# A change to a kernel

A Trainium2 kernel in raw Bass. Each change is traced through the code before it is run; then its result is given, and at the end why.

## The inputs

The reference program's inputs, by name, type and shape:

~~~text
L0_attn_a_x: float32 [4, 1024, 128]
L0_attn_a_v_w: float32 [128, 128]
L0_attn_a_v_b: float32 [128]
L0_attn_a_out_w: float32 [128, 128]
L0_attn_a_out_b: float32 [128]
L0_attn_a_qmod_w: float32 [128, 16]
L0_attn_a_qmod_b: float32 [16]
L0_attn_a_kmod_w: float32 [128, 16]
L0_attn_a_kmod_b: float32 [16]
L0_attn_a_gate_w: float32 [128, 256]
L0_attn_a_gate_b: float32 [256]
L0_attn_a_mod_w: float32 [128, 128]
L0_attn_a_mod_b: float32 [128]
L0_attn_a_mod_basis: float32 [8, 16, 16]
L0_attn_a_freqs: float32 [16, 16, 8, 2]
L0_attn_a_amps: float32 [16, 16, 8]
L0_attn_a_phases: float32 [16, 16, 8]
L0_attn_a_cq_w: float32 [128, 128]
L0_attn_a_ck_w: float32 [128, 128]
L0_attn_a_ffn_w1: float32 [128, 512]
L0_attn_a_ffn_b1: float32 [512]
L0_attn_a_ffn_w2: float32 [512, 128]
L0_attn_a_ffn_b2: float32 [128]
L0_attn_a_ln1_g: float32 [128]
L0_attn_a_ln1_b: float32 [128]
L0_attn_a_ln2_g: float32 [128]
L0_attn_a_ln2_b: float32 [128]
L0_attn_b_W_qkv: float32 [128, 3072]
L0_attn_b_W_f: float32 [64, 64]
L0_attn_b_b_f: float32 [64]
L0_attn_b_W_out: float32 [1024, 128]
L0_attn_b_b_out: float32 [128]
L0_ffn_gate_w: float32 [8, 128]
L0_ffn_lb_bias: float32 [8]
L0_ffn_w1: float32 [8, 128, 128]
L0_ffn_w2: float32 [8, 128, 128]
L0_ffn_cfc: float32 [128, 128]
L0_ffn_cproj: float32 [128, 128]
L1_attn_a_W_DQ: float32 [128, 32]
L1_attn_a_W_UQ: float32 [32, 128]
L1_attn_a_W_QR: float32 [32, 64]
L1_attn_a_W_DKV: float32 [128, 32]
L1_attn_a_W_UK: float32 [32, 128]
L1_attn_a_W_UV: float32 [32, 128]
L1_attn_a_W_KR: float32 [128, 4]
L1_attn_a_W_O: float32 [128, 128]
L1_attn_b_Wq: float32 [128, 1024]
L1_attn_b_Wkv: float32 [128, 128]
L1_attn_b_Wout: float32 [1024, 128]
L1_attn_b_bout: float32 [128]
L1_attn_b_rel_emb: float32 [32, 16]
L1_ffn_gate_w: float32 [8, 128]
L1_ffn_gate_b: float32 [8]
L1_ffn_rms_w: float32 [8]
L1_ffn_w1: float32 [8, 128, 256]
L1_ffn_b1: float32 [8, 256]
L1_ffn_w2: float32 [8, 256, 128]
L1_ffn_b2: float32 [8, 128]
~~~

## The kernel

This version passes the check below. Parts that the changes do not touch are left out, as marked.

~~~python
import math
from contextlib import ExitStack
import concourse.bass as bass
from concourse import mybir
F32 = mybir.dt.float32
BF16 = mybir.dt.bfloat16
I32 = mybir.dt.int32
ALU = mybir.AluOpType
ACT = mybir.ActivationFunctionType
AX = mybir.AxisListType
BATCH, SEQ, DIM = 4, 1024, 128
TOKENS = BATCH * SEQ
P = 128
GROUP_BLOCKS = 4
GROUP = GROUP_BLOCKS * P
# ... lines 16 to 20 left out
        self.eng, self.sem, self.per_turn, self.base, self.k = eng, sem, per_turn, turn * per_turn, 0
# ... lines 22 to 27 left out
def bcast(ap, n):
    return ap.unsqueeze(2).broadcast_to([ap.shape[0], ap.shape[1], n])
# ... lines 30 to 34 left out
    def sem(name):
        taken.append(nc.alloc_semaphore(f"{tag}_{name}"))
        return taken[-1]
# ... lines 38 to 68 left out
LN_STEPS = 6
# ... lines 70 to 76 left out
def load_l0_ffn(sp, D, C):
    E = 8
    for dst, src in ((C["l0_w1"][:, 0:E, :], D["L0_ffn_w1T"].rearrange("e d h -> d e h")), (C["l0_w1"][:, E, :], D["L0_ffn_cfcT"]),
                     (C["l0_w2"][:, 0:E, :], D["L0_ffn_w2T"].rearrange("e h d -> h e d")), (C["l0_w2"][:, E, :], D["L0_ffn_cprojT"]),
                     (C["l0_gw"][:], D["L0_ffn_gate_wT"]), (C["l0_lb"][:], D["L0_ffn_lb_bias"].broadcast_to([P, E])),
                     (C["l0_rank"][:], D["rank"].broadcast_to([P, E]))):
        sp.dma_start(dst, src).then_inc(C["ffn_in"], 16)
def load_l1_ffn(sp, D, C):
    E = 8
    for dst, src in ((C["l1_w1"][:], D["L1_ffn_w1"].rearrange("e d h -> d e h")),
                     (C["l1_w2"][:], D["L1_ffn_w2"].rearrange("t p d -> p t d")),
                     (C["l1_b1"][:], D["L1_ffn_b1"]), (C["l1_gw"][:], D["L1_ffn_gate_wT"]),
                     (C["l1_gb"][:], D["L1_ffn_gate_b"].broadcast_to([P, E])), (C["l1_rw"][:], D["L1_ffn_rms_w"].broadcast_to([P, E]))):
        sp.dma_start(dst, src).then_inc(C["ffn1_in"], 16)
def l1_ffn(nc, D, x, C, tag, out=None):
    E, H = 8, 256
    HT = E * H // P
    RMS_EPS = 1.1920928955078125e-07
    LAG, RING = 2, 4
    with ExitStack() as ctx:
# ... lines 97 to 100 left out
        sem = semaphores(nc, ctx, tag)
# ... lines 102 to 107 left out
        lg = sb("lg", [P, GROUP_BLOCKS, E])
        lq = sb("lq", [P, GROUP_BLOCKS, E])
# ... lines 110 to 118 left out
        xn_ready, xT_done, xt_ready, lg_done = sem("xn_ready"), sem("xT_done"), sem("xt_ready"), sem("lg_done")
# ... lines 120 to 122 left out
        G_STEPS = 15
        block = ctx.enter_context(nc.Block())
        @block.sync
        def _(sp):
            sp.dma_start(b2[:], D["L1_ffn_b2"].unsqueeze(0).broadcast_to([P, 8, DIM])).then_inc(b2_in, 16)
            if out is not None:
# ... lines 129 to 137 left out
        def _(dve):
# ... lines 139 to 145 left out
            def gate(gn):
                steps = Steps(dve, g_step, G_STEPS, gn)
                dve.wait_ge(lg_done, gn + 1)
                steps.done(nc.vector.tensor_tensor(lg[:], pG[:, 0:GROUP_BLOCKS * E].rearrange("p (k e) -> p k e", e=E),
                                                   gb[:].unsqueeze(1).broadcast_to([P, GROUP_BLOCKS, E]), ALU.add))
                steps.done(nc.vector.tensor_tensor(lq[:], lg[:], lg[:], ALU.mult))
                steps.done(nc.vector.tensor_reduce(tt[:], lq[:], AX.X, ALU.add))
                nc.vector.tensor_scalar(ms[:], tt[:], 1.0 / E, RMS_EPS, ALU.mult, ALU.add).then_inc(g_ms, 1)
# ... lines 154 to 158 left out
                steps.done(nc.vector.tensor_tensor(lg[:], lg[:], bcast(rr[:], E), ALU.mult))
                steps.done(nc.vector.tensor_tensor(lg[:], lg[:], rw[:].unsqueeze(1).broadcast_to([P, GROUP_BLOCKS, E]), ALU.mult))
                steps.done(nc.vector.tensor_reduce(tt[:], lg[:], AX.X, ALU.max))
                nc.vector.tensor_tensor(lg[:], lg[:], bcast(tt[:], E), ALU.subtract).then_inc(g_scores, 1)
# ... lines 163 to 169 left out
            def finish(g):
# ... lines 171 to 173 left out
                nc.vector.tensor_tensor(upd[:], pY[g % 2][:].rearrange("p (k d) -> p k d", d=DIM),
                                        b2s[:].unsqueeze(1).broadcast_to([P, GROUP_BLOCKS, DIM]), ALU.add).then_inc(x_step, 1)
# ... lines 176 to 196 left out
        def _(act):
            def to_xt(gn):
                act.wait_ge(xT_done, gn + 1)
                nc.scalar.activation(xt[:, gn % 2, :], pT[:], ACT.Copy).then_inc(xt_ready, 1)
# ... lines 201 to 203 left out
            to_xt(0)
            act.wait_ge(C["ffn1_in"], L1_LOADS * 16)
            for g in range(GROUPS):
                for f in range(HT):
                    n = g * HT + f
                    act.wait_ge(h_done, n + 1)
                    if n >= RING:
                        act.wait_ge(hT_used, n - RING + 1)
                    nc.scalar.activation(hT[:, n % RING, :], pH[n % RING][:], ACT.Gelu, bias=b1[:, f:f + 1]).then_inc(hT_ready, 1)
                    if g == 0 and f == 0:
                        gate_exp(0)
                    if g + 1 < GROUPS:
                        if f == 9:
                            to_xt(g + 1)
                        if f == 15:
                            gate_exp(g + 1)
        @block.tensor
        def _(pe):
            def transposes(gn):
                pe.wait_ge(xn_ready, gn + 1)
                for k in range(GROUP_BLOCKS):
                    ins = nc.tensor.transpose(pT[:, k * P:(k + 1) * P], xn[:, k, :], C["ident"][:])
                ins.then_inc(xT_done, 1)
            def logits(gn):
                pe.wait_ge(xt_ready, gn + 1)
                if gn:
                    pe.wait_ge(g_step, gn * G_STEPS)
                for k in range(GROUP_BLOCKS):
                    ins = nc.tensor.matmul(pG[:, k * E:(k + 1) * E], xt[:, gn % 2, k * P:(k + 1) * P], gw[:],
                                           start=True, stop=True)
                ins.then_inc(lg_done, 1)
            def up(n):
                if n >= RING:
                    pe.wait_ge(hT_ready, n - RING + 1)
                nc.tensor.matmul(pH[n % RING][:], w1[:, n % HT, :], xt[:, n // HT % 2, :], start=True, stop=True).then_inc(h_done, 1)
            def down(n):
                g, f = n // HT, n % HT
                if f == 0 and g >= 2:
                    pe.wait_ge(x_step, g - 1)
                pe.wait_ge(hT_ready, n + 1)
                for k in range(GROUP_BLOCKS):
                    ins = nc.tensor.matmul(pY[g % 2][:, k * P:(k + 1) * P], hT[:, n % RING, k * P:(k + 1) * P], w2[:, f, :],
                                           start=(f == 0 and k == 0), stop=(f == HT - 1), skip_group_check=True)
                ins.then_inc(hT_used, 1)
            transposes(0)
            pe.wait_ge(C["ffn1_in"], L1_LOADS * 16)
            logits(0)
            for n in range(GROUPS * HT):
                g, f = n // HT, n % HT
                up(n)
                if n >= LAG:
                    down(n - LAG)
                if g + 1 < GROUPS:
                    if f == 7:
                        transposes(g + 1)
                    if f == 10:
                        logits(g + 1)
            for n in range(GROUPS * HT - LAG, GROUPS * HT):
                down(n)
def l0_ffn(nc, D, x, C, tag, we_dram, ahead=None):
    E = 8
    HT = E + 1
    RING, LAG, XR = 4, 3, 3
    N = GROUPS * HT
    with ExitStack() as ctx:
        def sb(name, shape, dt=F32):
            return ctx.enter_context(nc.sbuf_tensor(f"{tag}_{name}", shape, dt))
        def pb(name, shape, dt=F32):
            return ctx.enter_context(nc.psum_tensor(f"{tag}_{name}", shape, dt))
        sem = semaphores(nc, ctx, tag)
        S = ln_scratch(sb)
        w1, w2, gw, lb, rank = (C[n] for n in ("l0_w1", "l0_w2", "l0_gw", "l0_lb", "l0_rank"))
        xn = sb("xn", [P, 2, GROUP_BLOCKS, DIM])
        xt = sb("xt", [P, XR, GROUP])
        rT = sb("rT", [P, RING, GROUP])
        hT = sb("hT", [P, RING, GROUP])
        G8 = [P, GROUP_BLOCKS, E]
        lg, sc, eq, sel1, sel2, sg, we = (sb(n, G8) for n in ("lg", "sc", "eq", "sel1", "sel2", "sg", "we"))
        mx, den = sb("mx", [P, GROUP_BLOCKS]), sb("den", [P, GROUP_BLOCKS])
        weT = sb("weT", [E, 2, GROUP])
        wB = sb("wB", [P, 2, E, GROUP])
        pH = [pb(f"pH{i}", [P, GROUP]) for i in range(RING)]
        pY = [pb(f"pY{i}", [P, GROUP]) for i in range(2)]
        pT, pG = pb("pT", [P, GROUP]), pb("pG", [P, GROUP])
        ln_step, ln_ve, ln_rough = sem("ln_step"), sem("ln_ve"), sem("ln_rough")
# ... lines 289 to 302 stand in the diff
                sp.dma_start(we_dram[par], weT[:, par, :]).then_inc(we_out[par], 16)
# ... lines 304 to 310 stand in the diff
                pool.wait_ge(ln_ve, gn + 1)
                nc.gpsimd.tensor_tensor(S["y"][:], S["ve"][:], C["mhalf"][:, 0:GROUP_BLOCKS], ALU.pow).then_inc(ln_rough, 1)
        @block.vector
        def _(dve):
            def src(gn):
                return lambda k: x[:, (gn + 1) * GROUP_BLOCKS + k, :]
            def ln_first(steps, gn):
                for k in range(GROUP_BLOCKS):
                    ins = nc.vector.bn_stats(S["st"][:, k, :], src(gn)(k))
                steps.done(ins)
                ln_variance(nc, S, steps, ln_ve)
            def ln_second(steps, gn):
                ln_newton(nc, dve, S, steps, ln_rough, gn + 1)
                if gn >= 2:
                    dve.wait_ge(xT_done, gn - 1)
                ln_apply(nc, src(gn), xn[:, gn % 2], S).then_inc(xn_ready, 1)
                steps.close()
            def spread(t):
                return t[:].unsqueeze(1).broadcast_to(G8)
            def best(steps, sel):
                steps.done(nc.vector.tensor_reduce(mx[:], sc[:], AX.X, ALU.max))
                steps.done(nc.vector.tensor_tensor(eq[:], sc[:], bcast(mx[:], E), ALU.is_ge))
                steps.done(nc.vector.tensor_tensor(eq[:], eq[:], spread(rank), ALU.mult))
                steps.done(nc.vector.tensor_reduce(mx[:], eq[:], AX.X, ALU.max))
                steps.done(nc.vector.tensor_tensor(sel[:], eq[:], bcast(mx[:], E), ALU.is_equal))
            def gate_first(steps, gn):
                dve.wait_ge(lg_done, gn + 1)
                nc.vector.tensor_copy(lg[:], pG[:, 0:GROUP_BLOCKS * E].rearrange("p (k e) -> p k e", e=E)).then_inc(lg_ready, 1)
                dve.wait_ge(lg_ready, gn + 1)
                steps.done(nc.vector.tensor_tensor(sc[:], lg[:], spread(lb), ALU.add))
                best(steps, sel1)
            def gate_second(steps):
                steps.done(nc.vector.scalar_tensor_tensor(sc[:], sel1[:], -3e38, sc[:], ALU.mult, ALU.add))
                best(steps, sel2)
            def gate_weights(steps, gn):
                steps.done(nc.vector.tensor_tensor(sel1[:], sel1[:], sel2[:], ALU.add))
                dve.wait_ge(sg_ready, gn + 1)
                steps.done(nc.vector.tensor_tensor(sg[:], sg[:], sel1[:], ALU.mult))
                steps.done(nc.vector.tensor_reduce(den[:], sg[:], AX.X, ALU.add))
                steps.done(nc.vector.tensor_scalar(den[:], den[:], 1e-6, None, ALU.add))
                steps.done(nc.vector.reciprocal(mx[:], den[:]))
                if gn:
                    dve.wait_ge(we_done, gn)
                steps.done(nc.vector.tensor_tensor(we[:], sg[:], bcast(mx[:], E), ALU.mult))
                steps.close()
# ... lines 356 to 363 stand in the diff
            def finish(g):
                dve.wait_ge(hT_used, (g + 1) * HT)
                xs = x[:, (g + 1) * GROUP_BLOCKS:(g + 2) * GROUP_BLOCKS, :]
                nc.vector.tensor_tensor(xs, xs, pY[g % 2][:].rearrange("p (k d) -> p k d", d=DIM), ALU.add).then_inc(x_done, 1)
            lns, gs = ([Steps(dve, step, n, gn) for gn in (0, 1)] for step, n in ((ln_step, LN_STEPS), (g_step, G_STEPS)))
            ln_first(lns[0], 0)
# ... lines 370 to 378 stand in the diff
            for g in range(GROUPS):
                more = g + 2 < GROUPS
                lns, gs = Steps(dve, ln_step, LN_STEPS, g + 2), Steps(dve, g_step, G_STEPS, g + 2)
                if more:
                    ln_first(lns, g + 2)
                weigh(g, 0)
                if more:
                    ln_second(lns, g + 2)
                weigh(g, 1)
                weigh(g, 2)
                if g:
                    finish(g - 1)
                weigh(g, 3)
                weigh(g, 4)
                if more:
                    gate_first(gs, g + 2)
                weigh(g, 5)
                if more:
                    gate_second(gs)
                weigh(g, 6)
                if more:
                    gate_weights(gs, g + 2)
                weigh(g, 7)
            finish(GROUPS - 1)
        @block.scalar
        def _(act):
            def to_xt(gn):
                act.wait_ge(xT_done, gn + 1)
                nc.scalar.activation(xt[:, gn % XR, :], pT[:], ACT.Copy).then_inc(xt_ready, 1)
            def gate_sigmoid(gn):
                act.wait_ge(lg_ready, gn + 1)
                nc.scalar.activation(sg[:], lg[:], ACT.Sigmoid).then_inc(sg_ready, 1)
            def to_weT(gn):
                act.wait_ge(we_done, gn + 1)
                if gn >= 2:
                    act.wait_ge(we_out[gn % 2], 16 * (gn // 2))
                nc.scalar.activation(weT[:, gn % 2, :], pT[0:E, :], ACT.Copy).then_inc(weT_ready, 1)
            def relu(n):
                act.wait_ge(h_done, n + 1)
                if n >= RING:
                    g, f = (n - RING) // HT, (n - RING) % HT
                    act.wait_ge(wb_used, g * E + min(f + 1, E))
                nc.scalar.activation(rT[:, n % RING, :], pH[n % RING][:], ACT.Relu).then_inc(r_ready, 1)
            def square(n):
                act.wait_ge(r_ready, n + 1)
                to = rT
                if n % HT == E:
                    to = hT
# ... lines 427 to 440 stand in the diff
                g, f = n // HT, n % HT
                if f == (1 if g else 4) and g + 1 < GROUPS:
                    to_weT(g + 1)
                square(n)
                if g + 2 < GROUPS:
                    if f == (4 if g else 6):
                        to_xt(g + 2)
                    if f == (6 if g else 7):
                        gate_sigmoid(g + 2)
        @block.tensor
# ... lines 451 to 459 stand in the diff
                ins.then_inc(xT_done, 1)
            def logits(gn):
                pe.wait_ge(xt_ready, gn + 1)
                if gn:
                    pe.wait_ge(lg_ready, gn)
                for k in range(GROUP_BLOCKS):
                    ins = nc.tensor.matmul(pG[:, k * E:(k + 1) * E], xt[:, gn % XR, k * P:(k + 1) * P], gw[:],
                                           start=True, stop=True)
# ... lines 468 to 479 stand in the diff
            def up(n):
                if n >= RING:
                    pe.wait_ge(r_ready, n - RING + 1)
                nc.tensor.matmul(pH[n % RING][:], w1[:, n % HT, :], xt[:, n // HT % XR, :], start=True, stop=True).then_inc(h_done, 1)
            def down(n):
                g, f = n // HT, n % HT
                if f == 0 and g >= 2:
                    pe.wait_ge(x_done, g - 1)
                if f < E:
                    pe.wait_ge(wb_used, g * E + f + 1)
                else:
                    pe.wait_ge(s_ready, (g + 1) * HT)
                for k in range(GROUP_BLOCKS):
                    ins = nc.tensor.matmul(pY[g % 2][:, k * P:(k + 1) * P], hT[:, n % RING, k * P:(k + 1) * P], w2[:, f, :],
                                           start=(f == 0 and k == 0), stop=(f == HT - 1), skip_group_check=True)
                ins.then_inc(hT_used, 1)
# ... lines 496 to 507 stand in the diff
                if n == 4:
                    weights_T(1)
                down(n - LAG)
                if g >= 1 and f == 1 and g + 1 < GROUPS:
                    weights_T(g + 1)
                if g + 2 < GROUPS:
                    if f == (3 if g else 5):
                        transposes(g + 2)
                    if f == (5 if g else 7):
                        logits(g + 2)
            for n in range(N - LAG, N):
                down(n)
def l0_attn_b(nc, D, x, C, W, tag):
    HEADS, HD = 16, 64
    INNER = HEADS * HD
    PAIRS = HEADS // 2
    TB = SEQ // P
    RING = 4
    HALVES = SEQ // GROUP
    with ExitStack() as ctx:
        def sb(name, shape, dt=F32):
            return ctx.enter_context(nc.sbuf_tensor(f"{tag}_{name}", shape, dt))
        def pb(name, shape, dt=F32):
            return ctx.enter_context(nc.psum_tensor(f"{tag}_{name}", shape, dt))
        sem = semaphores(nc, ctx, tag)
        S = ln_scratch(sb)
        wq, wk = sb("wq", [P, INNER]), sb("wk", [P, INNER])
        wvo = sb("wvo", [P, HEADS, DIM])
        ones, eps = sb("ones", [P, 1]), sb("eps", [P, 1])
        xn = sb("xn", [P, 2, GROUP_BLOCKS, DIM])
        xt = sb("xt", [P, 2, GROUP])
        qT = sb("qT", [P, PAIRS, SEQ])
        kr = sb("kr", [P, RING, INNER])
        ksum = sb("ksum", [P, INNER])
        ksd = sb("ksd", [P, PAIRS, 32])
        gS = sb("gS", [P, INNER])
        mS = sb("mS", [P, PAIRS, DIM])
        dn = sb("dn", [P, 2, GROUP])
        cT = sb("cT", [P, PAIRS, GROUP])
        pA = [pb(f"pA{i}", [P, GROUP]) for i in range(RING)]
        pG = [pb(f"pG{i}", [P, GROUP]) for i in range(2)]
        pY, pT = pb("pY", [P, GROUP]), pb("pT", [P, GROUP])
        y_bank = (pY, pT)
        setup, folded, qk_folded, vo_folded = sem("setup"), sem("folded"), sem("qk_folded"), sem("vo_folded")
        ln_step, ln_ve, ln_rough = sem("ln_step"), sem("ln_ve"), sem("ln_rough")
        xn_ready, xT_done, xt_ready, biased = sem("xn_ready"), sem("xT_done"), sem("xt_ready"), sem("biased")
        k_done, k_raw, k_ready, k_summed = sem("k_done"), sem("k_raw"), sem("k_ready"), sem("k_summed")
        q_done, q_used = sem("q_done"), sem("q_used")
        g_done, g_ready, m_done, m_ready = sem("g_done"), sem("g_ready"), sem("m_done"), sem("m_ready")
        ks_done, ksd_ready, nd_done, dn_ready, r_ready = (sem(n) for n in
                                                         ("ks_done", "ksd_ready", "nd_done", "dn_ready", "r_ready"))
        bc_done, c_ready, down_done, x_done = sem("bc_done"), sem("c_ready"), sem("down_done"), sem("x_done")
        block = ctx.enter_context(nc.Block())
        @block.gpsimd
        def _(pool):
            nc.gpsimd.memset(ksd[:], 0.0).then_inc(setup, 1)
            nc.gpsimd.memset(ones[:], 1.0).then_inc(setup, 1)
            nc.gpsimd.memset(eps[:], 1e-6).then_inc(setup, 1)
            def powers(gn):
                pool.wait_ge(ln_ve, gn + 1)
                nc.gpsimd.tensor_tensor(S["y"][:], S["ve"][:], C["mhalf"][:, 0:GROUP_BLOCKS], ALU.pow).then_inc(ln_rough, 1)
            def add_bias(gn):
                pool.wait_ge(xn_ready, gn + 1)
                xs = x[:, (gn + 1) * GROUP_BLOCKS:(gn + 2) * GROUP_BLOCKS, :]
                bo = W["bo"][:].unsqueeze(1).broadcast_to([P, GROUP_BLOCKS, DIM])
                nc.gpsimd.tensor_tensor(xs, xs, bo, ALU.add).then_inc(biased, 1)
            def add_keys(b, tb):
                pool.wait_ge(k_ready, b * 2 * TB + 2 * tb + 2)
                if tb == 1:
                    if b:
                        pool.wait_ge(ks_done, b)
                    nc.gpsimd.tensor_tensor(ksum[:], kr[:, 0, :], kr[:, 1, :], ALU.add).then_inc(k_summed, 2)
                else:
                    pool.wait_ge(k_summed, b * TB + tb)
                    nc.gpsimd.tensor_tensor(ksum[:], ksum[:], kr[:, tb % RING, :], ALU.add).then_inc(k_summed, 1)
            powers(0)
            powers(1)
            pool.wait_ge(C["l0b_in"], 16 * L0B_LOADS)
            for b in range(BATCH):
                for tb in range(1, TB):
# ... lines 588 to 677 left out
        def _(act):
            def to_xt(gn):
                act.wait_ge(xT_done, gn + 1)
                nc.scalar.activation(xt[:, gn % 2, :], pT[:], ACT.Copy).then_inc(xt_ready, 1)
# ... lines 682 to 700 left out
            to_xt(0)
            to_xt(1)
            for b in range(BATCH):
# ... lines 704 to 708 left out
                if b < BATCH - 1:
                    to_xt(2 * b + 2)
# ... lines 711 to 716 left out
                if b < BATCH - 1:
                    to_xt(2 * b + 3)
        @block.tensor
        def _(pe):
            def transposes(gn):
# ... lines 722 to 724 left out
                if gn:
                    pe.wait_ge(xt_ready, gn)
# ... lines 727 to 730 left out
            def keys(b, tb):
                if tb % GROUP_BLOCKS == 0:
                    pe.wait_ge(xt_ready, 2 * b + tb // GROUP_BLOCKS + 1)
                for i in range(2):
                    if tb >= 2:
                        pe.wait_ge(k_raw, b * 2 * TB + 2 * (tb - 2) + i + 1)
                    elif b:
# ... lines 738 to 812 left out
            for b in range(BATCH):
# ... lines 814 to 834 left out
                for half in range(HALVES):
                    for t in range(4):
                        spread(b, half, t)
                    if half:
                        pe.wait_ge(xt_ready, min(2 * b + 4, GROUPS))
# ... lines 840 to 846 left out
def load_l0_attn_b(sp, D, C, W):
    for dst, src in ((W["wf"][:], D["L0_attn_b_W_f"]),
# ... lines 849 to 851 left out
                     (W["bo"][:], D["L0_attn_b_b_out"].broadcast_to([P, DIM])),
                     (W["bf"][:], D["L0_attn_b_b_f2"]),
                     (W["bfr"][:].rearrange("p (a d) -> p a d", d=64), D["L0_attn_b_b_f"].unsqueeze(1).broadcast_to([P, 8, 64])),
# ... lines 855 to 857 left out
def send_parts(sp, dram, b, rows, part, par, cols, repeat, sent):
    for p, (pos, n) in enumerate(RUNS):
        src = part[rows, par, p:p + 1, :].broadcast_to([rows.stop - rows.start, n, GROUP]) if repeat else part[rows, par, 0:n, :]
# ... lines 861 to 871 left out
def attention_two_pass(nc, C, D, tag, qs, ks, qd, kd, qm, km, table, rows, v_all, cx, den, mask):
# ... lines 873 to 894 left out
    with ExitStack() as ctx:
# ... lines 896 to 899 left out
        sem = semaphores(nc, ctx, tag)
# ... lines 901 to 966 left out
        def table_of(eng, n, src):
# ... lines 968 to 971 left out
            if s // QUAD == 7:
                return src.rearrange("p (a t) -> p a t", a=2), t[:, at:at + 256].unsqueeze(1).broadcast_to([P, 2, 256])
            return src, t[:, at:at + GROUP]
        @block.gpsimd
        def _(pool):
# ... lines 977 to 980 left out
            for g in range(QUADS * NB):
# ... lines 982 to 984 left out
                for j, heads in ((0, 2), (2, 1)):
# ... lines 986 to 988 left out
                    if b == 7:
                        es = es.rearrange("p h (a t) -> p h a t", a=2)
                        t = t[:, :, 0:256].unsqueeze(2).broadcast_to([P, heads, 2, 256])
# ... lines 992 to 1224 left out
def clear_stack(nc, x, rows, first=0, n=STACKS * 4):
# ... lines 1226 to 1228 left out
    return nc.scalar.activation(words[:, bass.ds(first, n), :], zeros.unsqueeze(1).broadcast_to([height, n, GROUP]), ACT.Copy)
def fill_stacks(sp, D, qs, ks, ready):
    for dst, name in ((qs[51:54], "minus_ones"), (ks[48:51], "ones"), (ks[MAX_ROWS:MAX_ROWS + 3], "ones")):
        rows = dst.shape[0]
        sp.dma_start(dst.rearrange("p s j t -> p (s j) t"), D[name][0:rows].unsqueeze(1).broadcast_to([rows, STACKS * 4, SEQ])).then_inc(ready, 16)
def l0a_project(nc, D, x, C, tag, h0, v_all, pooled, qd, kd, qm, km, qs, ks, T):
    SCALE = -0.15 / 8 ** 0.5
    with ExitStack() as ctx:
# ... lines 1237 to 1240 left out
        sem = semaphores(nc, ctx, tag)
# ... lines 1242 to 1255 left out
        xn_ready, xT_done, xt_ready, h0_ready = sem("xn_ready"), sem("xT_done"), sem("xt_ready"), sem("h0_ready")
# ... lines 1257 to 1264 left out
        def _(sp):
# ... lines 1266 to 1268 left out
            sp.dma_start(vb[:], D["L0_attn_a_v_b"].broadcast_to([P, DIM])).then_inc(w_in, 16)
# ... lines 1270 to 1304 left out
        def _(dve):
# ... lines 1306 to 1326 left out
            with dve.Fori(0, BATCH) as b:
                for par in (0, 1):
# ... lines 1329 to 1338 left out
                    nc.vector.tensor_tensor(v_all[:, par * GROUP_BLOCKS:(par + 1) * GROUP_BLOCKS, bass.ds(b * DIM, DIM)],
                                            pV[:].rearrange("p (k d) -> p k d", d=DIM),
                                            vb[:].unsqueeze(1).broadcast_to([P, GROUP_BLOCKS, DIM]), ALU.add).then_inc(v_ready, 1)
# ... lines 1342 to 1347 left out
        def _(act):
            def to_xt(gn, par):
                act.wait_ge(xT_done, gn + 3)
                nc.scalar.activation(xt[:, par, :], pT[:], ACT.Copy, accum_out=total[:, par:par + 1]).then_inc(total_ready, 1)
                nc.scalar.activation(xr[:, par, :], pR[:], ACT.Copy).then_inc(xt_ready, 1)
            clear_stack(nc, x, ks[64:P])
            to_xt(0, 0)
            with act.Fori(0, BATCH) as b:
                for par in (0, 1):
# ... lines 1357 to 1368 left out
                    to_xt(g + 1, 1 - par)
# ... lines 1370 to 1372 left out
        def _(pe):
# ... lines 1374 to 1386 left out
            with pe.Fori(0, BATCH) as b:
                for par in (0, 1):
                    g = b * 2 + par
                    pe.wait_ge(xt_ready, g + 1)
# ... lines 1391 to 1402 left out
def l0a_table(nc, D, C, tag, pooled, mods, table, qs, ks, qd, kd, qm, km, T):
    H, M, R = 16, 16, 8
# ... lines 1405 to 1412 left out
        sem = semaphores(nc, ctx, tag)
# ... lines 1414 to 1553 left out
def l0a_output(nc, D, x, C, tag, h0, cx, den, out=None):
    FT = 4
    with ExitStack() as ctx:
# ... lines 1557 to 1560 left out
        sem = semaphores(nc, ctx, tag)
# ... lines 1562 to 1585 left out
        def _(sp):
# ... lines 1587 to 1595 left out
            sp.dma_start(ob[:], D["L0_attn_a_out_b"].broadcast_to([P, DIM])).then_inc(p_in, 16)
# ... lines 1597 to 1601 left out
            for dst, name in ((g1, "ln1_g"), (c1, "ln1_b"), (g2, "ln2_g"), (c2, "ln2_b")):
                sp.dma_start(dst[:], D[f"L0_attn_a_{name}"].broadcast_to([P, DIM])).then_inc(w_in, 16)
# ... lines 1604 to 1621 left out
        def _(dve):
            def spread(t):
                return t[:].unsqueeze(1).broadcast_to(B4)
# ... lines 1625 to 1788 left out
def l1b_project(nc, D, x, C, tag, ks, qd, vd, table):
# ... lines 1790 to 1792 left out
    with ExitStack() as ctx:
# ... lines 1794 to 1797 left out
        sem = semaphores(nc, ctx, tag)
# ... lines 1799 to 1809 left out
        xn_ready, xT_done, xt_ready = sem("xn_ready"), sem("xT_done"), sem("xt_ready")
# ... lines 1811 to 1879 left out
        def _(act):
            def to_xt(g):
                act.wait_ge(xT_done, g + 1)
                if g >= 2:
                    act.wait_ge(q_done, (g - 1) * QT)
                nc.scalar.activation(xt[:, g % 2, :], pT[:], ACT.Copy)
                nc.scalar.activation(xr[:, g % 2, :], pR[:], ACT.Copy).then_inc(xt_ready, 1)
# ... lines 1887 to 1894 left out
            to_xt(0)
            for g in range(GROUPS):
# ... lines 1897 to 1899 left out
                if g + 1 < GROUPS:
                    to_xt(g + 1)
# ... lines 1902 to 1904 left out
        def _(pe):
            def transposes(g):
                pe.wait_ge(xn_ready, g + 1)
                if g:
                    pe.wait_ge(xt_ready, g)
# ... lines 1910 to 1915 left out
            def keys_values(g):
                pe.wait_ge(xt_ready, g + 1)
# ... lines 1918 to 1941 left out
def attention_strips(nc, D, x, tag, qd, ks, vd, table, rdd):
# ... lines 1943 to 1983 left out
    with ExitStack() as ctx:
# ... lines 1985 to 1988 left out
        sem = semaphores(nc, ctx, tag)
# ... lines 1990 to 2011 left out
        def _(sp):
# ... lines 2013 to 2046 left out
            def spread_sums(r):
# ... lines 2048 to 2056 left out
                sp.dma_start(rb[:].rearrange("p h q -> p (h q)"), rdd[r % 2:r % 2 + 1].broadcast_to([P, HG * P])
                             ).then_inc(r_in, 16)
            sp.dma_start(last[:], D["L1_attn_b_rel_last"].broadcast_to([P, 2 * HG])).then_inc(last_in, 16)
# ... lines 2060 to 2063 left out
            sp.dma_start(bo[:], D["L1_attn_b_bout"].broadcast_to([P, DIM])).then_inc(w_in, 16)
# ... lines 2065 to 2088 left out
        def _(pool):
# ... lines 2090 to 2101 left out
            def fill(G, heads):
                for h in heads:
                    if G:
                        pool.wait_ge(m_done, ((G - 1) * U + U - 3) * HG + h + 1)
                    nc.gpsimd.tensor_copy(tab[:, h, 2 * P:], last[:, G % 2 * HG + h:G % 2 * HG + h + 1].broadcast_to([P, SEQ - 2 * P])
# ... lines 2107 to 2113 left out
            nc.gpsimd.tensor_tensor(rows, rows, bo[:].unsqueeze(1).broadcast_to([P, BLOCKS, DIM]), ALU.add).then_inc(biased, 1)
# ... lines 2115 to 2123 left out
        def _(pe):
            def scores(n):
# ... lines 2126 to 2131 left out
                elif i == 0:
# ... lines 2133 to 2267 left out
def l1_attn_a(nc, D, x, C, tag, out=None):
    with ExitStack() as ctx:
        cx = nc.dram_tensor(f"{tag}_ctx", (BATCH * DIM, SEQ), F32, kind="Internal").ap()
        den = nc.dram_tensor(f"{tag}_den", (BATCH * 16, SEQ), F32, kind="Internal").ap()
        with ExitStack() as inner:
# ... lines 2273 to 2280 left out
            def ahead(sp, j):
                if j == 0:
                    sp.dma_start(ceiling[:], D["causal_ceiling"]).then_inc(ceiling_in, 16)
                load_head(sp, qs, ks, dram, 0, 0, j, loaded0)
            l1a_project(nc, D, x, C, f"{tag}p", v_all, dram, ahead)
            attention_columns(nc, D, C, f"{tag}a", dram, v_all, cx, den, qs, ks, ceiling, loaded0, ceiling_in)
        l1a_output(nc, D, x, C, f"{tag}o", cx, den, out)
def l1a_project(nc, D, x, C, tag, v_all, dram, ahead):
    L = 100
    R = 68
    with ExitStack() as ctx:
# ... lines 2292 to 2295 left out
        sem = semaphores(nc, ctx, tag)
# ... lines 2297 to 2311 left out
        xn_ready, xT_done, xt_ready = sem("xn_ready"), sem("xT_done"), sem("xt_ready")
# ... lines 2313 to 2320 left out
        def _(sp):
# ... lines 2322 to 2326 left out
            for b in range(BATCH):
                for par in (0, 1):
                    g = b * 2 + par
                    t = slice(par * GROUP, (par + 1) * GROUP)
                    if 3 <= g <= 6:
                        for p in (0, 1):
                            sp.wait_ge(sent[p], 16 * SENDS * 2)
                        ahead(sp, g - 3)
# ... lines 2335 to 2386 left out
        def _(act):
            def to_xt(gn):
                act.wait_ge(xT_done, gn + 3)
                nc.scalar.activation(xt[:], pT[:], ACT.Copy).then_inc(xt_ready, 1)
            to_xt(0)
            with act.Fori(0, BATCH) as b:
                for par in (0, 1):
# ... lines 2394 to 2405 left out
                    to_xt(g + 1)
        @block.tensor
        def _(pe):
# ... lines 2409 to 2418 left out
            with pe.Fori(0, BATCH) as b:
                for par in (0, 1):
                    g = b * 2 + par
                    pe.wait_ge(xt_ready, g + 1)
# ... lines 2423 to 2460 left out
        sem = semaphores(nc, ctx, tag)
# ... lines 2462 to 2598 left out
def l1a_output(nc, D, x, C, tag, cx, den, out=None):
    with ExitStack() as ctx:
# ... lines 2601 to 2604 left out
        sem = semaphores(nc, ctx, tag)
# ... lines 2606 to 2615 left out
        def _(sp):
# ... lines 2617 to 2635 left out
            if out is not None:
# ... lines 2637 to 2681 left out
def build(nc, D, out):
    with ExitStack() as ctx:
# ... lines 2684 to 2719 left out
        with ExitStack() as stages:
# ... lines 2721 to 2723 left out
            def ahead(sp):
                load_l0_attn_b(sp, D, C, W)
                load_l1_ffn(sp, D, C)
            l0_ffn(nc, D, x, C, "f0", we, ahead=ahead)
# ... lines 2728 to 2734 left out
def kernel(**inputs):
# ... lines 2736 to 2765 left out
    arrays = {
# ... lines 2767 to 2770 left out
        "positions": positions, "window": np.broadcast_to(window, (64, SEQ)),
# ... lines 2772 to 2835 left out
~~~

## The check

Each version is built for the chip and then run in the instruction-level simulator with its race detector on. The run must end, and the outputs must be finite and agree with the reference within bounds. A version can fail by a data race, a semaphore race, a deadlock, NaN or inf, wrong values, a read of memory that it has not written, or a refusal by the build. The simulator fills memory that was never written with NaN and refuses most reads of bytes that still belong to an earlier tile.

## Change 1, to the kernel above

~~~diff
--- before.py
+++ after.py
@@ -289,14 +289,13 @@
         xn_ready, xT_done, xt_ready, lg_done = sem("xn_ready"), sem("xT_done"), sem("xt_ready"), sem("lg_done")
         g_step, lg_ready, sg_ready = sem("g_step"), sem("lg_ready"), sem("sg_ready")
         we_done, weT_ready, wb_used = sem("we_done"), sem("weT_ready"), sem("wb_used")
-        we_out, we_in = [sem("we_out0"), sem("we_out1")], [sem("we_in0"), sem("we_in1")]
+        we_out = [sem("we_out0"), sem("we_out1")]
+        we_in = [[sem(f"we_in{par}_experts{e}") for e in range(0, E, 2)] for par in (0, 1)]
         h_done, r_ready, s_ready, hT_used, x_done = (sem(n) for n in ("h_done", "r_ready", "s_ready", "hT_used", "x_done"))
         G_STEPS = 18
         block = ctx.enter_context(nc.Block())
         @block.sync
         def _(sp):
-            if ahead is not None:
-                ahead(sp)
             for g in range(GROUPS):
                 par = g % 2
                 sp.wait_ge(weT_ready, g + 1)
@@ -304,7 +303,10 @@
                 sp.wait_ge(we_out[par], 16 * (g // 2 + 1))
                 if g >= 2:
                     sp.wait_ge(wb_used, (g - 1) * E)
-                sp.dma_start(wB[:, par], we_dram[par:par + 1].broadcast_to([P, E, GROUP])).then_inc(we_in[par], 16)
+                for e in range(0, E, 2):
+                    sp.dma_start(wB[:, par, e:e + 2], we_dram[par:par + 1, e:e + 2].broadcast_to([P, 2, GROUP])).then_inc(we_in[par][e // 2], 16)
+                if g == 1 and ahead is not None:
+                    ahead(sp)
         @block.gpsimd
         def _(pool):
             for gn in range(GROUPS):
@@ -356,8 +358,8 @@
             def weigh(g, e):
                 n = g * HT + e
                 dve.wait_ge(s_ready, n + 1)
-                if e == 0:
-                    dve.wait_ge(we_in[g % 2], 16 * (g // 2 + 1))
+                if e % 2 == 0:
+                    dve.wait_ge(we_in[g % 2][e // 2], 16 * (g // 2 + 1))
                 if n >= RING:
                     dve.wait_ge(hT_used, n - RING + 1)
                 nc.vector.tensor_tensor(hT[:, n % RING, :], rT[:, n % RING, :], wB[:, g % 2, e, :], ALU.mult).then_inc(wb_used, 1)
@@ -370,9 +372,9 @@
             ln_second(lns[0], 0)
             ln_first(lns[1], 1)
             gate_first(gs[0], 0)
-            ln_second(lns[1], 1)
             gate_second(gs[0])
             gate_weights(gs[0], 0)
+            ln_second(lns[1], 1)
             gate_first(gs[1], 1)
             gate_second(gs[1])
             gate_weights(gs[1], 1)
@@ -427,14 +429,13 @@
                     act.wait_ge(hT_used, n - RING + 1)
                 nc.scalar.activation(to[:, n % RING, :], rT[:, n % RING, :], ACT.Square).then_inc(s_ready, 1)
             to_xt(0)
-            relu(0)
-            square(0)
-            gate_sigmoid(0)
-            to_xt(1)
-            for n in (1, 2):
+            for n in range(3):
                 relu(n)
                 square(n)
+                if n == 0:
+                    gate_sigmoid(0)
             to_weT(0)
+            to_xt(1)
             gate_sigmoid(1)
             for n in range(3, N):
                 relu(n)
@@ -451,9 +452,7 @@
         def _(pe):
             def transposes(gn):
                 pe.wait_ge(xn_ready, gn + 1)
-                if gn == 1:
-                    pe.wait_ge(xt_ready, 1)
-                elif gn:
+                if gn:
                     pe.wait_ge(weT_ready, gn)
                 for k in range(GROUP_BLOCKS):
                     ins = nc.tensor.transpose(pT[:, k * P:(k + 1) * P], xn[:, gn % 2, k, :], C["ident"][:])
@@ -468,12 +467,7 @@
                 ins.then_inc(lg_done, 1)
             def weights_T(gn):
                 pe.wait_ge(g_step, (gn + 1) * G_STEPS)
-                if gn == 0:
-                    pe.wait_ge(xt_ready, 2)
-                elif gn == 1:
-                    pe.wait_ge(weT_ready, 1)
-                else:
-                    pe.wait_ge(xt_ready, gn + 1)
+                pe.wait_ge(xt_ready, gn + 1)
                 for k in range(GROUP_BLOCKS):
                     ins = nc.tensor.transpose(pT[0:E, k * P:(k + 1) * P], we[:, k, :], C["ident"][:])
                 ins.then_inc(we_done, 1)
@@ -496,12 +490,11 @@
             transposes(0)
             pe.wait_ge(C["ffn_in"], FFN_LOADS * 16)
             logits(0)
-            up(0)
+            for n in range(3):
+                up(n)
+            weights_T(0)
             transposes(1)
-            up(1)
             logits(1)
-            up(2)
-            weights_T(0)
             for n in range(3, N):
                 g, f = n // HT, n % HT
                 up(n)
~~~

### Trace

1. The diff by hunk.
 - Semaphores: `we_in` goes from two semaphores to 2 × 4, named `we_in{par}_experts{e}`. `we_out` is unchanged.
 - `sp`: `ahead(sp)` moves from before the loop to the end of turn g = 1. The one load of `wB[:, par]` becomes four loads of `wB[:, par, e:e + 2]`.
 - `weigh`: the wait on `we_in` is made at every even e.
 - Vector prologue: `ln_second(lns[1], 1)` moves after `gate_weights(gs[0], 0)`.
 - Scalar prologue: relu and square for 0, 1, 2 with `gate_sigmoid(0)` after n = 0, then `to_weT(0)`, `to_xt(1)`, `gate_sigmoid(1)`.
 - `transposes(gn)`: for every gn > 0 waits `weT_ready >= gn`.
 - `weights_T(gn)`: always waits `xt_ready >= gn + 1`.
 - Tensor prologue: `up(0..2)`, `weights_T(0)`, `transposes(1)`, `logits(1)`.

2. Semaphore budget. The function's printed list is 3 + 4 + 3 + 3 + 2 + 8 + 5 = 28, formerly 22. `l0_attn_b` prints 4 + 3 + 4 + 4 + 2 + 4 + 5 + 4 = 30 through the same helper, so 28 is no new peak against the 256 that the Trainium skill gives per core. The names differ by par and e.

3. Load shapes. `wB` is [P, 2, E, GROUP], so `wB[:, par, e:e + 2]` is [P, 2, 512]. The source `we_dram[par:par + 1, e:e + 2]` is [1, 2, 512] broadcast to [P, 2, GROUP]. Partitions stay in dim 0 of the destination, and the values e = 0, 2, 4, 6 cover all eight experts. A repeated source is legal; no destination element is named twice.

4. Can `weigh` read a slice before it lands? At e = 0 the wait is on index 0, which covers e = 0 and 1; e = 2 covers 2 and 3; e = 6 covers 6 and 7. Counts: g = 0 and g = 1 wait for 16, g = 2 for 32 on par 0, g = 7 for 64 on par 1. Each semaphore gets exactly one load of 16 per turn of its parity, so these agree.

5. Can two loads share a semaphore in flight? The load for g = 2 is issued after `sp.wait_ge(wb_used, (g - 1) * E)`, that is 8. The eighth increment is that of weigh(0,7), which follows the vector engine's waits on all four par 0 semaphores. The first loads have therefore landed, and their readers have finished. For g = 7 the bound is 48, the end of group 5, on the same parity. The separate semaphores meet the skill's warning that two DMAs in flight on one semaphore can fill each other's count.

6. DRAM side: can the write of `we_dram[0]` for g = 2 overtake the four reads for g = 0? The write waits for `weT_ready` 3, hence `we_done` 3, hence weights_T(2) on the tensor queue at n = 10 (g = 1, f = 1). There `down(7)` comes first and waits `wb_used >= 8`, so every group 0 load has completed. For g = 3, n = 19 has down(16), g = 1 and f = 7, which waits 16. The chain holds. The read after the write waits `we_out[par]` at 16 * (g // 2 + 1).

7. `weT` reuse is untouched: `to_weT(2)` waits `we_out[0] >= 16`.

8. Prologue walk for a deadlock.
 - Vector: ln_first(0), then ln_second(0) gives `xn_ready` 1; then ln_first(1) and gate_first(0).
 - Tensor: transposes(0) gives `xT_done` 1. Scalar: to_xt(0) gives `xt_ready` 1. Tensor: logits(0) gives `lg_done` 1, then up(0..2) without ring waits give `h_done` 3.
 - Scalar: relu(0), square(0), then gate_sigmoid(0) waits `lg_ready` 1, which gate_first(0)'s copy gives. `sg_ready` is 1.
 - Vector: gate_second(0), then gate_weights(0) passes `sg_ready` 1 and ends at `g_step` 18: 6 steps in the first part, 6 in the second, 6 in the third.
 - Scalar meanwhile does relu and square 1 and 2 and stands at to_weT(0).
 - Tensor: weights_T(0) sees `g_step` 18 and `xt_ready` 1; `we_done` 1. Scalar: `weT_ready` 1.
 - Vector: ln_second(1) needs `ln_rough` 2, which the pool gives from `ln_ve` 2, set in ln_first(1). `xn_ready` is 2.
 - Tensor: transposes(1) gives `xT_done` 2. Scalar: to_xt(1) gives `xt_ready` 2. Tensor: logits(1) passes `lg_ready` 1 and gives `lg_done` 2.
 - Vector: gate_first(1) gives `lg_ready` 2. Scalar: gate_sigmoid(1) gives `sg_ready` 2. Vector: gate_weights(1) passes `we_done` 1 and ends at `g_step` 36.
 No cycle here.

9. First loop trips. Tensor n = 3: up(3), then down(0) waits `wb_used` 1. That needs weigh(0,0), which needs `s_ready` 1 and `we_in[0][0]` 16; sp serves this from `weT_ready` 1 with no `wb_used` wait at g = 0. Before it the vector engine runs ln_first(2), which waits on nothing from the tensor engine. n = 4: up(4) waits `r_ready` 1; weights_T(1) passes `g_step` 36 and `xt_ready` 2. Scalar n = 4: relu(4) waits `wb_used` 1, then to_weT(1) waits `we_done` 2. Both are met.

10. The bank `pT`, where scalar reads and tensor writes could collide. Tensor's new order is T(0), W(0), T(1), W(1), T(2) at n = 5, then W(2) at n = 10, T(3) at n = 12. W(0) waits `xt_ready` 1, after the read of T(0). T(1) waits `weT_ready` 1, after the read of W(0). W(1) waits `xt_ready` 2, T(2) waits `weT_ready` 2, W(2) waits `xt_ready` 3, T(3) waits `weT_ready` 3. Scalar's order to_xt(0), to_weT(0), to_xt(1), to_weT(1) at n = 4, to_xt(2) at n = 6, to_weT(2) at n = 10 matches. Had the old order stayed on either engine, this rule would lock; it was changed on both. The last, W(7), is at g = 6, f = 1 and waits `xt_ready` 8; to_xt(7) is issued at g = 5, f = 4. Closed.

11. Single buffers around the moved gates. `lg` is overwritten by gate_first(1), after gate_weights(0) waited `sg_ready` 1, so the sigmoid's read has ended. `sg` is overwritten by gate_sigmoid(1) after `lg_ready` 2, whose copy follows the vector's use of `sg` and a complete round through `weights_T(0)` at `g_step` 18. `we` is overwritten only after `we_done` 1. `pG` is rewritten only after `lg_ready` 1.

12. Does the layer norm scratch survive the longer gap between ln_first(1) and ln_second(1)? The gate lines write `lg, sc, eq, sel1, sel2, sg, we, mx, den` and none of `S`. The pool writes `S["y"]` for turn 1 only after `ln_ve` 2, and turn 2 needs `ln_ve` 3, set in the loop. ln_first(2) follows gate_first(1), whose `lg_done` 2 lies behind `xn_ready` 2, so the apply step's reads have ended. `Steps` bodies are partly left out, but `ln_step` and `g_step` count separately, so interleaving alters no target.

13. `ahead` at g = 1. Its printed lines are `dma_start` calls that increment `ffn1_in` and loads into `W`; some lines of `load_l0_attn_b` are left out. No printed line of `l0_ffn` reads their targets. `l0_attn_b` prints `pool.wait_ge(C["l0b_in"], 16 * L0B_LOADS)` and `l1_ffn` waits `ffn1_in`. The call runs exactly once, as GROUPS = 8 passes g = 1.

14. Weighing. No cycle, short count or unordered overlap came out. The riskiest new access is transposes(1) into `pT` directly behind weights_T(0); `pe.wait_ge(weT_ready, gn)` closes it. Next is the reuse of `we_dram` under four reads, closed by `down(7)` waiting `wb_used` 8. The remaining doubt lies in the left-out helpers. The forecast is a pass.

Verdict before the run: it passes the check (chance of passing: 92 in 100).

### Result

The version passed the check. It also gave the right result on a Trainium2 chip.

## Why change 1 passed

A near version failed with a semaphore race:

~~~text
SemaphoreRace: DVE (I-11060) waits for semaphore $123 f0_we_in0 >= 16, which can be met by SP (I-10822) (incremented it to 16) and also by SP (I-10825) (incremented it to 64): on hardware the wait may pass after either.
~~~

From that version to this one:

~~~diff
--- before.py
+++ after.py
@@ -290,5 +290,6 @@
         g_step, lg_ready, sg_ready = sem("g_step"), sem("lg_ready"), sem("sg_ready")
         we_done, weT_ready, wb_used = sem("we_done"), sem("weT_ready"), sem("wb_used")
-        we_out, we_in = [sem("we_out0"), sem("we_out1")], [sem("we_in0"), sem("we_in1")]
+        we_out = [sem("we_out0"), sem("we_out1")]
+        we_in = [[sem(f"we_in{par}_experts{e}") for e in range(0, E, 2)] for par in (0, 1)]
         h_done, r_ready, s_ready, hT_used, x_done = (sem(n) for n in ("h_done", "r_ready", "s_ready", "hT_used", "x_done"))
         G_STEPS = 18
@@ -304,5 +305,5 @@
                     sp.wait_ge(wb_used, (g - 1) * E)
                 for e in range(0, E, 2):
-                    sp.dma_start(wB[:, par, e:e + 2], we_dram[par:par + 1, e:e + 2].broadcast_to([P, 2, GROUP])).then_inc(we_in[par], 16)
+                    sp.dma_start(wB[:, par, e:e + 2], we_dram[par:par + 1, e:e + 2].broadcast_to([P, 2, GROUP])).then_inc(we_in[par][e // 2], 16)
                 if g == 1 and ahead is not None:
                     ahead(sp)
@@ -359,5 +360,5 @@
                 dve.wait_ge(s_ready, n + 1)
                 if e % 2 == 0:
-                    dve.wait_ge(we_in[g % 2], 16 * (g // 2 * (E // 2) + e // 2 + 1))
+                    dve.wait_ge(we_in[g % 2][e // 2], 16 * (g // 2 + 1))
                 if n >= RING:
                     dve.wait_ge(hT_used, n - RING + 1)
~~~

The easiest place to break was the split of one `wB` load into four, all in flight together. Each load now increments its own semaphore, `.then_inc(we_in[par][e // 2], 16)`, and `weigh` waits on that one: `dve.wait_ge(we_in[g % 2][e // 2], 16 * (g // 2 + 1))`. Between two turns of one parity, `sp.wait_ge(wb_used, (g - 1) * E)` keeps the next load back until the old slices have been read, so one load at a time stands behind each count.

The near version sent all four loads to `we_in[par]` and counted `16 * (g // 2 * (E // 2) + e // 2 + 1)`. For the first slice that is 16. The message says that `f0_we_in0 >= 16` can be met by I-10822, which brought the count to 16, and by I-10825, which brought it to 64. Those are likely the loads of experts 0 and 1 and of experts 6 and 7. A later load could thus release a product whose slice had not landed.

The message shows the race. The deciding rule is on the Trainium skill's DMA page: DMAs do not complete in issue order, and two in flight on one semaphore can fill each other's count, so each needs its own, unless the wait counts every load in flight. The near version on a chip is not run; by that page stale weights are possible there.

The trace in hindsight. The forecast was right. Steps 4 and 5 decided it: each even expert waits on its own semaphore, each semaphore gets one 16 per turn of its parity, and step 5 cites the page's warning about a shared count, which is the near version's fault. Recounted: 28 semaphores against 22 before, 64 for g = 7 on parity 1, 18 gate steps, and `down(7)` waiting for `wb_used` 8 all hold. Step 10's reordering of `pT` is sound too: either old order, on scalar or tensor, would have locked. Steps 12 and 13 leaned on left-out lines of `Steps` and the load helpers; the pass settles those for the simulator, and the chip run gave the right result.

To carry over. When one DMA is split into several that are in flight together, check that each has its own semaphore and that every consumer waits on the semaphore of its own slice, or that a wait on a shared one counts every load in flight; a smaller running count on a shared semaphore does not tell which load landed.
